# A change to a kernel

A Trainium2 kernel in raw Bass for eight cores. Each change is traced through the code before it is run; then its result is given, and at the end why.

## The inputs

From the reference program:

~~~python
kernel_name = 'mk_prb_d1_jaxref_1024_b3e958'
def setup_inputs(seed: int = 0):
    np.random.seed(seed)
    _w = jnp.asarray
    def _L0_attn_setup():
        import jax, jax.numpy as jnp
        import numpy as np
        EMBED_DIM = 1024
        NUM_HEADS = 16
        HEAD_DIM = EMBED_DIM // NUM_HEADS
        key = jax.random.key(seed)
        k1, k2, k3 = jax.random.split(key, 3)
        B, S, E = (2, 2048, EMBED_DIM)
        x = jax.random.normal(k1, (B, S, E), dtype=jnp.float32)
        w_qkv = jax.random.normal(k2, (3 * E, E), dtype=jnp.float32) * (1.0 / np.sqrt(E))
        w_out = jax.random.normal(k3, (E, E), dtype=jnp.float32) * (1.0 / np.sqrt(E))
        return {'x': x, 'w_qkv': w_qkv, 'w_out': w_out}
    _L0_attn_in = _L0_attn_setup()
    def _L0_ffn_setup():
        import jax, jax.numpy as jnp
        import numpy as np
        B, S, D, H, E, K = (4, 2048, 1024, 4096, 4, 2)
        key = jax.random.key(seed)
        ks = jax.random.split(key, 7)
        s1 = 1.0 / np.sqrt(D)
        s2 = 1.0 / np.sqrt(H)
        return {'x': jax.random.normal(ks[0], (B, S, D), jnp.float32), 'w1': jax.random.uniform(ks[1], (E, D, H), jnp.float32, -s1, s1), 'b1': jax.random.uniform(ks[2], (E, H), jnp.float32, -s1, s1), 'w2': jax.random.uniform(ks[3], (E, H, D), jnp.float32, -s2, s2), 'b2': jax.random.uniform(ks[4], (E, D), jnp.float32, -s2, s2), 'wr': jax.random.uniform(ks[5], (D, E), jnp.float32, -s1, s1), 'br': jax.random.uniform(ks[6], (E,), jnp.float32, -s1, s1)}
    _L0_ffn_in = _L0_ffn_setup()
    _d = {
        "L0_attn_x": _L0_attn_in["x"],
        "L0_attn_w_qkv": _L0_attn_in["w_qkv"],
        "L0_attn_w_out": _L0_attn_in["w_out"],
        "L0_ffn_w1": _L0_ffn_in["w1"],
        "L0_ffn_b1": _L0_ffn_in["b1"],
        "L0_ffn_w2": _L0_ffn_in["w2"],
        "L0_ffn_b2": _L0_ffn_in["b2"],
        "L0_ffn_wr": _L0_ffn_in["wr"],
        "L0_ffn_br": _L0_ffn_in["br"],
    }
    _x0 = _d["L0_attn_x"]
    _d["L0_attn_x"] = jax.random.normal(jax.random.fold_in(jax.random.key(seed), 1), (8, 2048, 1024), dtype=_x0.dtype)
    del _x0
    return _d
~~~

## The kernel

This version passes the check below. Parts that the changes do not touch are left out, as marked.

~~~python
import contextlib
import numpy as np
import concourse.bass as bass
import concourse.mybir as mybir
from concourse.bass_utils import run_bass_kernel_spmd
F32 = mybir.dt.float32
BF16 = mybir.dt.bfloat16
I32 = mybir.dt.int32
AF = mybir.ActivationFunctionType
ALU = mybir.AluOpType
AX = mybir.AxisListType
S = 2048
D = 1024
NE = 4
HID = 4096
NTS = 16
NDC = 8
NPAIR = 8
PITCH = 1152
FULL = 1024
CAP = 1088
ENGINES = ("sync", "gpsimd", "tensor", "vector", "scalar")
class _Plan:
    def __init__(self):
        self.blocks = [{e: [] for e in ENGINES}]
        self.conds = {}
    def brk(self, cond=None):
        self.blocks.append({e: [] for e in ENGINES})
        if cond is not None:
            self.conds[len(self.blocks) - 1] = cond
    def emit(self, eng, fn):
        self.blocks[-1][eng].append(fn)
    def choose(self, cond, arms):
        def two(e, eng, a, b):
            with e.If(cond(eng)):
                for f in a:
                    f(e)
            with e.Else():
                for f in b:
                    f(e)
        for eng in ENGINES:
            a, b = arms[0][eng], arms[1][eng]
            self.emit(eng, lambda e, eng=eng, a=a, b=b: two(e, eng, a, b))
# ... lines 44 to 48 left out
            def body(e, ops):
                if cond is None:
                    for f in ops:
                        f(e)
                else:
                    with e.If(cond(e)):
                        for f in ops:
                            f(e)
# ... lines 57 to 62 left out
def build_nc():
    nc = bass.Bass("TRN2", target_bir_lowering=False)
    x_h = nc.dram_tensor("x", [S, D], F32, kind="ExternalInput")
    wqk_h = nc.dram_tensor("wqk", [NPAIR, 128, 2048], F32, kind="ExternalInput")
    wv_h = nc.dram_tensor("wv", [2, 128, 4096], F32, kind="ExternalInput")
    wo_h = nc.dram_tensor("wo", [128, 8192], F32, kind="ExternalInput")
    w1_h = nc.dram_tensor("w1", [NE, D, HID], F32, kind="ExternalInput")
    b1_h = nc.dram_tensor("b1", [NE, HID], F32, kind="ExternalInput")
    w2_h = nc.dram_tensor("w2", [NE, HID, D], F32, kind="ExternalInput")
    b2_h = nc.dram_tensor("b2", [NE, D], F32, kind="ExternalInput")
    wr_h = nc.dram_tensor("wrt", [NE, D], F32, kind="ExternalInput")
    br_h = nc.dram_tensor("br", [NE], F32, kind="ExternalInput")
    y_h = nc.dram_tensor("y", [S, D], F32, kind="ExternalOutput")
    xn_h = nc.dram_tensor("xn_tm", [S, D], BF16, kind="Internal")
    base = (nc.sbuf_base + 31) // 32 * 32
    def at(name, shape, dt, off):
        return nc.alloc_sbuf_tensor_at(name, shape, dt, offset=base + off)
    top = [0]
    def small(name, shape, dt=F32):
        size = 2 if dt == BF16 else 4
        for s in shape[1:]:
            size *= s
        t = at(name, shape, dt, top[0])
        top[0] += (size + 31) // 32 * 32
        return t
    ident = small("ident", [128, 128])
    tri = small("tri", [128, 128])
    onesq = small("onesq", [128, 128])
    b1_sb = small("b1_sb", [128, 128])
    hfake = small("hfake", [128, 128], BF16)
# ... lines 93 to 101 left out
    br_bc = small("br_bc", [128, 4])
# ... lines 103 to 110 left out
    b1st = at("b1st", [32, 512], F32, top[0])
# ... lines 112 to 144 left out
    SMALL = 14080
    assert top[0] <= SMALL, top[0]
    o_xn, o_v, o_g, o_qk = SMALL, SMALL + 32768, SMALL + 65536, SMALL + 81920
    o_p = o_qk + 16384
    o_cat = o_p + 24576
    o_wv = o_cat + 32768
    o_wp = o_wv + 16384
    o_xg = o_wp + 8192
    xn_fm = at("xn_fm", [128, NDC * S], BF16, o_xn)
    v_sb = at("v_sb", [128, NTS * NPAIR * 192], BF16, o_v)
    q_sb = [at(f"q{i}", [128, S], BF16, o_qk + 8192 * i) for i in range(2)]
    k_sb = [at(f"k{i}", [128, S], BF16, o_qk + 4096 + 8192 * i) for i in range(2)]
    p_sb = [at(f"p{i}", [128, 1024], BF16, o_p + 2048 * i) for i in range(3)]
    rcp = at("rcp", [128, 512], F32, o_p + 6144)
    usb = [at(f"usb{i}", [128, 1024], F32, o) for i, o in enumerate((o_wv, o_p + 16384, o_qk))]
    coefT = at("coefT", [128, S], BF16, o_p + 20480)
    cat = at("cat", [128, NPAIR * S], BF16, o_cat)
    wv = [at(f"wv{i}", [128, 4096], BF16, o_wv + 8192 * i) for i in range(2)]
    wo = at("wo_sb", [128, 8192], BF16, o_wv)
    wp = [at(f"wp{i}", [128, 2048], BF16, o_wp + 4096 * i) for i in range(2)]
    wr_bc = at("wr_bc", [128, 4096], F32, o_xg)
    junk = at("junk", [128, 1024], BF16, o_xg + 16384)
    ohB = at("ohB", [128, 64 * 80], BF16, o_xg)
    ohA = [at(f"ohA{i}", [128, 2048], BF16, o_xg + 10240 + 4096 * i) for i in range(2)]
    xt_off = [o_wv + 8192 + 4096 * t for t in range(2)] + [o_p + 4096 * t for t in range(6)] + \
        [o_cat + 4096 * t for t in range(8)]
    xt = [at(f"xt{t}", [128, 2048], F32, xt_off[t]) if t % 2 == 0 else None for t in range(NTS)]
    xr = [at(f"xr{i}", [128, 1024], F32, o) for i, o in
          enumerate((o_wp, o_wp + 4096, o_p + 16384))]
    w1b = [at(f"w1b{i}", [128, 4096], BF16, o_xn + 8192 * i) for i in range(4)]
    h_sb = at("h_sb", [128, 16 * PITCH], BF16, o_v)
    gacc = at("gacc", [128, 1024], F32, o_v + 36864)
    c8 = at("c8", [8, 1024], F32, o_p + 16384)
    cst = at("cst", [128, 1024], BF16, o_wp + 6144)
    dst4 = [at(f"dst{i}", [128, 1024], F32, o_cat + 36864 + 4096 * i) for i in range(4)]
    gw = at("gw", [128, 4096], BF16, o_v + 40960)
    w2b = [at(f"w2b{i}", [128, 4096], BF16, o_qk + 8192 * i) for i in range(4)]
    yacc = at("yacc", [128, 9 * 1024], F32, o_cat)
    xg = at("xg", [128, 8 * PITCH], BF16, o_xg)
    xstA = [at(f"xstA{i}", [128, 1024], BF16, o_p + 8192 + 2048 * i) for i in range(4)]
    xstB = [at(f"xstB{i}", [128, 1024], BF16, o_cat + 36864 + 2048 * i) for i in range(9)]
    assert o_xg + 18432 <= nc.sbuf_top - base, (o_xg + 18432, nc.sbuf_top - base)
    def xtile(ts):
        return xt[ts - ts % 2][:, (ts % 2) * 1024:(ts % 2 + 1) * 1024]
    P01 = nc.alloc_psum_tensor("P01", [128, 1024], F32)
    P23 = nc.alloc_psum_tensor("P23", [128, 1024], F32)
    P45 = nc.alloc_psum_tensor("P45", [128, 1024], F32)
    P67 = nc.alloc_psum_tensor("P67", [128, 1024], F32)
    SB = [P01, P23]
    FB = [P67[:, 0:512], P67[:, 512:1024]]
    ctx = contextlib.ExitStack()
    names = ["SX", "SWR", "SWO", "SXN", "SB2", "ST", "SV", "SS", "SG", "SXT", "SGW"]
    for pre, n in (("SXD", 8), ("SWV", 2), ("SWQ", 2), ("SXR", 3), ("SY", 3), ("SA", 2),
                   ("SGA", 9), ("SWA", 4), ("SWB", 4), ("SCD", 4), ("SAH", 4)):
        names += [f"{pre}{i}" for i in range(n)]
    sem = {n: ctx.enter_context(nc.semaphore(n)) for n in names}
    C = {n: 0 for n in sem}
    P = _Plan()
    def W(eng, s, v):
        if v > 0:
            P.emit(eng, lambda e, s=s, v=v: e.wait_ge(sem[s], v))
    def I(eng, s, fn, n=1):
        if n >= 16 and C[s] > 0:
            W(eng, s, C[s])
        C[s] += n
        v = C[s]
        P.emit(eng, lambda e, fn=fn, s=s, n=n: fn(e).then_inc(sem[s], n))
        return v
    def E(eng, fn):
        P.emit(eng, fn)
    def VD(fn):
        E("vector", fn)
        E("vector", lambda v: v.drain())
    for j in range(8):
        I("sync", f"SXD{j}", lambda e, j=j: e.dma_start(
            xt[2 * j][:].rearrange("p (t d) -> p t d", d=1024),
            x_h.ap()[j * 256:(j + 1) * 256, :].rearrange("(t p) d -> p t d", p=128)), 16)
        if j == 0:
            v_b1 = I("sync", "SX", lambda e: e.dma_start(
                b1st[:].rearrange("r (k c) -> r k c", k=4),
                b1_h.ap().rearrange("k (r c) -> r k c", r=32)), 16)
            v_wr = I("sync", "SX", lambda e: e.dma_start(
                wr_bc[0:1, :], wr_h.ap().rearrange("(a k) d -> a (k d)", a=1)), 16)
            v_br = I("sync", "SWR", lambda e: e.dma_start(
                br_bc[:], bass.AP(br_h, 0, [[0, 128], [1, 4]])), 16)
    v_wq = {}
    def load_wqk(hp):
        v_wq[hp] = I("gpsimd", f"SWQ{hp % 2}", lambda g: g.dma_start(wp[hp % 2][:], wqk_h.ap()[hp]), 16)
    def load_wv(i):
        I("gpsimd", f"SWV{i}", lambda g: g.dma_start(wv[i][:], wv_h.ap()[i]), 16)
    def _consts1(g):
        g.memset(ident[:], 1.0)
        g.memset(onesq[:], 1.0)
        g.memset(identb[:], 1.0)
        g.memset(ceps[:], 1e-5)
# ... lines 240 to 243 left out
        g.drain()
        g.affine_select(out=ident[:], in_=ident[:], compare_op=ALU.is_equal,
                        fill=0.0, base=0, pattern=[[-1, 128]], channel_multiplier=1)
        return g.affine_select(out=identb[:], in_=identb[:], compare_op=ALU.is_equal,
                               fill=0.0, base=0, pattern=[[-1, 128]], channel_multiplier=1)
    def _consts2(g):
# ... lines 250 to 258 left out
        g.tensor_copy(iotb[:], iot_i[:])
        for e_ in range(NE):
            g.memset(sel[:, e_ * 8 + e_:e_ * 8 + e_ + 1], 1.0 / 32.0)
        g.affine_select(out=tri[:], in_=tri[:], compare_op=ALU.is_gt, fill=0.0,
# ... lines 263 to 266 left out
                        pattern=[[1, 4], [-1, 4]], channel_multiplier=0)
        return g.affine_select(out=tri_bf[:], in_=tri_bf[:], compare_op=ALU.is_ge, fill=0.0,
                               base=0, pattern=[[1, 128]], channel_multiplier=-1)
    v_c1 = I("gpsimd", "SG", _consts1)
    load_wv(0)
    load_wqk(0)
    v_c2 = I("gpsimd", "SG", _consts2)
    W("scalar", "SG", v_c1)
    W("tensor", "SG", v_c1)
    W("tensor", "SX", v_b1)
    v_tr = 0
    for e_ in range(NE):
        v_tr = I("tensor", "ST", lambda t, e_=e_: t.transpose(
            P45[0:128, e_ * 32:(e_ + 1) * 32], b1st[0:32, e_ * 128:(e_ + 1) * 128], ident[0:32, 0:32]))
    W("scalar", "ST", v_tr)
    v_b1c = I("scalar", "SS", lambda s: s.activation(b1_sb[:], P45[:, 0:128], AF.Identity))
    W("tensor", "SX", v_wr)
    v_wb = {}
    for c in range(8):
        bank = (P45, P67)[c // 2 % 2][:, c % 2 * 512:(c % 2 + 1) * 512]
        if c == 0:
            W("tensor", "SS", v_b1c)
        if c >= 4:
            W("tensor", "SS", v_wb[c - 4])
        v_t = I("tensor", "ST", lambda t, c=c, bank=bank: t.matmul(
            bank, onesq[0:1, :], wr_bc[0:1, c * 512:(c + 1) * 512], start=True, stop=True))
        W("scalar", "ST", v_t)
        v_wb[c] = I("scalar", "SS", lambda s, c=c, bank=bank: s.activation(
            wr_bc[:, c * 512:(c + 1) * 512], bank, AF.Identity))
    W("scalar", "SS", v_b1c)
    v_hf = I("scalar", "SS", lambda s: s.activation(hfake[:], b1_sb[:], AF.Gelu))
    guard = [("SS", v_wb[6]), ("SS", v_wb[7])]
    bank_i = [0]
    trg = [("ST", 0), ("ST", 0)]
    xn_ev = {}
    v_xn = {}
    v_xst = {}
    v_tr = {}
    k_ev, q_ev, v_ev = {}, {}, {}
    done = set()
    mv3 = mv[:].rearrange("p (t c) -> p t c", c=2)
    def group(key, pre, mms, evict):
        def gen():
            b = bank_i[0] % 2
            bank_i[0] += 1
            W("tensor", *guard[b])
            for s, v in pre():
                W("tensor", s, v)
            for i, fn in enumerate(mms):
                f = lambda t, fn=fn: fn(t, FB[b])
                if i + 1 < len(mms):
                    E("tensor", f)
                else:
                    guard[b] = evict(FB[b], I("tensor", "ST", f))
                    done.add(key)
                yield
        return gen()
    def qk_group(hp, tt, isq, eng="vector"):
        w = wp[hp % 2]
        dst = (q_sb if isq else k_sb)[hp % 2]
        o = 0 if isq else 128
        def pre():
            return [(f"SWQ{hp % 2}", v_wq[hp])] + [xn_ev[ts] for ts in range(tt * 4, tt * 4 + 4)]
        mms = [lambda t, bank, dc=dc: t.matmul(
            bank, w[:, dc * 256 + o:dc * 256 + o + 128],
            xn_fm[:, dc * S + tt * 512:dc * S + (tt + 1) * 512],
            start=(dc == 0), stop=(dc == NDC - 1)) for dc in range(NDC)]
        def evict(bank, v):
            W("vector", "ST", v)
            e = I("vector", "SV", lambda d: d.tensor_copy(dst[:, tt * 512:(tt + 1) * 512], bank))
            (q_ev if isq else k_ev)[(hp, tt)] = ("SV", e)
            return ("SV", e)
        return group(("q" if isq else "k", hp, tt), pre, mms, evict)
    def v_group(half, ts, on_act):
        def pre():
            return [(f"SWV{half}", 16), xn_ev[ts]]
        mms = [lambda t, bank, dc=dc: t.matmul(
            bank, xn_fm[:, dc * S + ts * 128:dc * S + (ts + 1) * 128],
            wv[half][:, dc * 512:(dc + 1) * 512],
            start=(dc == 0), stop=(dc == NDC - 1)) for dc in range(NDC)]
        def evict(bank, v):
            dst = bass.AP(v_sb, (ts * NPAIR + half * 4) * 192,
                          [[NTS * NPAIR * 192, 128], [192, 4], [128, 2], [1, 64]])
            src = bank.rearrange("p (g h c) -> p g h c", g=4, h=2)
            if on_act:
                W("scalar", "ST", v)
                r = ("SS", I("scalar", "SS", lambda s: s.activation(dst, src, AF.Identity)))
            else:
                W("vector", "ST", v)
                r = ("SV", I("vector", "SV", lambda d: d.tensor_copy(dst, src)))
            v_ev[(half, ts)] = r
            return r
        return group(("v", half, ts), pre, mms, evict)
    def run_all(g):
        for _ in g:
            pass
    def logit(ts, k, half):
        if (ts, k, half) == (0, 0, 0):
            W("vector", "SS", v_wb[7])
            W("vector", "SWR", C["SWR"])
            W("vector", "SG", v_c2)
        if half == 0:
            E("vector", lambda v: v.drain())
        E("vector", lambda v: v.scalar_tensor_tensor(
            junk[:, half * 512:(half + 1) * 512], xtile(ts)[:, half * 512:(half + 1) * 512], mv[:, 2 * ts:2 * ts + 1],
            wr_bc[:, k * 1024 + half * 512:k * 1024 + (half + 1) * 512],
            ALU.subtract, ALU.mult,
            accum_out=lraw[:, half * 64 + ts * 4 + k:half * 64 + ts * 4 + k + 1]))
    xnb = [at(f"xnb{i}", [128, 1024], BF16, o_qk + 8192 + 2048 * i) for i in range(4)]
    def norm_stats(j):
        W("vector", f"SXD{j}", 16)
        for ts in (2 * j, 2 * j + 1):
            for h in range(2):
                E("vector", lambda v, ts=ts, h=h: v.bn_stats(
                    bst[:, (ts % 4) * 12 + h * 6:(ts % 4) * 12 + h * 6 + 6],
                    xtile(ts)[:, h * 512:(h + 1) * 512]))
        E("vector", lambda v: v.drain())
        v_mv = 0
        for ts in (2 * j, 2 * j + 1):
            v_mv = I("vector", "SV", lambda v, ts=ts: v.bn_aggr(
                mv[:, 2 * ts:2 * ts + 2],
                bst[:, (ts % 4) * 12:(ts % 4) * 12 + 12].rearrange("p (h c) -> p h c", c=6)))
        sl = slice(2 * j, 2 * j + 2)
        E("vector", lambda v: v.drain())
        v_ng = I("vector", "SV", lambda v: v.tensor_scalar_mul(nmr_a[:, sl], mv3[:, sl, 0], -1.0))
        W("scalar", "SV", v_mv)
        E("scalar", lambda s: s.activation(std_a[:, sl], mv3[:, sl, 1], AF.Ln, bias=ceps[:, 0:1]))
        E("scalar", lambda s: s.drain())
        v_r = I("scalar", "SS", lambda s: s.activation(
            r_a[:, sl], std_a[:, sl], AF.Exp, scale=cm05[:, 0:1]))
        W("gpsimd", "SS", v_r)
        W("gpsimd", "SV", v_ng)
        return I("gpsimd", "SG", lambda g: g.tensor_tensor(
            nmr_a[:, sl], nmr_a[:, sl], r_a[:, sl], ALU.mult))
    def norm_rows(ts, v_nm):
        W("scalar", "SG", v_nm)
        if ts >= 4:
            W("scalar", "ST", v_tr[ts - 4])
            W("scalar", "SXN", 16 * (ts - 3))
        v_xn[ts] = I("scalar", "SS", lambda s: s.activation(
            xnb[ts % 4][:], xtile(ts), AF.Identity, bias=nmr_a[:, ts:ts + 1], scale=r_a[:, ts:ts + 1]))
        W("sync", "SS", v_xn[ts])
        if ts >= 1:
            W("sync", "SXN", C["SXN"])
        C["SXN"] += 16
        E("sync", lambda e: e.dma_start(
            xn_h.ap()[ts * 128:(ts + 1) * 128, :], xnb[ts % 4][:]).then_inc(sem["SXN"], 16))
    def transpose_in(ts):
        tb = SB[ts % 2]
        W("tensor", "SS", v_xn[ts])
        W("tensor", *trg[ts % 2])
        for dc in range(NDC):
            fn = (lambda t, dc=dc: t.matmul(
                tb[:, dc * 128:(dc + 1) * 128], xnb[ts % 4][:, dc * 128:(dc + 1) * 128],
                identb[:], start=True, stop=True))
            if dc < NDC - 1:
                E("tensor", fn)
            else:
                v_tr[ts] = I("tensor", "ST", fn)
    def transpose_out(ts):
        eng = "vector" if ts % 2 == 0 else "scalar"
        W(eng, "ST", v_tr[ts])
        dst = bass.AP(xn_fm, ts * 128, [[NDC * S, 128], [S, NDC], [1, 128]])
        src = SB[ts % 2][:].rearrange("p (c t) -> p c t", t=128)
        if ts % 2 == 0:
            xn_ev[ts] = ("SV", I("vector", "SV", lambda v: v.tensor_copy(dst, src)))
        else:
            xn_ev[ts] = ("SS", I("scalar", "SS", lambda s: s.activation(dst, src, AF.Identity)))
        trg[ts % 2] = xn_ev[ts]
    first_logits = [(ts, k, half) for ts in (0, 1, 2, 3, 8) for k in range(NE) for half in range(2)]
    for j in range(10):
        if j < 8:
            v_nm = norm_stats(j)
        if 1 <= j <= 8:
            transpose_out(2 * j - 2)
            transpose_out(2 * j - 1)
        if j < 8:
            norm_rows(2 * j, v_nm)
            norm_rows(2 * j + 1, v_nm)
            if j == 6:
                load_wqk(1)
        if j >= 2:
            for ts in (2 * j - 4, 2 * j - 3):
                run_all(v_group(0, ts, True))
            if j % 2 == 1:
                run_all(qk_group(0, (j - 3) // 2, False))
                run_all(qk_group(0, (j - 3) // 2, True))
        if j < 8:
            transpose_in(2 * j)
            transpose_in(2 * j + 1)
        for _ in range((0, 0, 4, 5, 5, 5, 5, 5, 5, 6)[j]):
            logit(*first_logits.pop(0))
        if j == 5:
            E("vector", lambda v: v.drain())
            v_t01 = I("vector", "SV", lambda v: v.memset(cnt[:, 0:1], 0.0))
            W("gpsimd", "SV", v_t01)
            load_wv(1)
    steps = [(hp, qt, kb) for hp in range(NPAIR) for qt in range(4) for kb in range(4 * qt + 4)]
    n_st = len(steps)
    v_qk, v_exp, v_msk, v_av = {}, {}, {}, {}
    v_mult = {}
    last_u = [("SV", C["SV"])] * 2
    u_read = [("SG", C["SG"])]
    pend, later = [], []
    W("scalar", "SV", C["SV"])
    W("scalar", "SG", v_c2)
    W("tensor", "SG", v_c2)
    W("vector", "SG", v_c2)
    W("vector", "SXN", C["SXN"])
    def geom(i):
        hp, qt, kb = steps[i]
        jd = max(kb - 4 * qt, 0)
        return hp, qt, kb, 128 * jd, 512 - 128 * jd
    def need(key):
        while key not in done:
            fill(1)
    def emit_qk(i):
        hp, qt, kb, qo, n = geom(i)
        need(("k", hp, kb // 4))
        need(("q", hp, qt))
        sb = SB[i % 2]
        if i >= 2:
# ... lines 489 to 506 left out
        hp, qt, kb, qo, n = geom(i)
# ... lines 508 to 519 left out
    def emit_av(i):
        hp, qt, kb, qo, n = geom(i)
# ... lines 522 to 525 left out
        half = hp // 4
        need(("v", half, kb))
        W("tensor", *v_ev[(half, kb)])
        st, sp = kb == 0, kb == 4 * qt + 3
        p = p_sb[i % 3]
        o = (kb * NPAIR + hp) * 192
        for h in range(2):
            fn = (lambda t, h=h: t.matmul(
                P45[:, h * 512 + qo:(h + 1) * 512], v_sb[:, o + h * 64:o + h * 64 + 128],
                p[:, h * 512:h * 512 + n], start=st, stop=sp))
            if kb == 0:
                W("tensor", *last_u[h])
            if h == 0:
                E("tensor", fn)
            else:
                v_av[i] = I("tensor", "ST", fn)
        if sp:
            u = usb[0 if hp < 4 else 1 if hp < NPAIR - 1 else 2]
            W("vector", "ST", v_av[i])
            W("vector", *u_read[0])
            for h in range(2):
                last_u[h] = ("SV", I("vector", "SV", lambda v, h=h: v.tensor_copy(
                    u[:, h * 512:(h + 1) * 512], P45[:, h * 512:(h + 1) * 512])))
            pend.append(lambda: normalise(hp, qt, u, last_u[1]))
    def normalise(hp, qt, u, copied):
        W("scalar", *copied)
        W("scalar", *u_read[0])
        E("scalar", lambda s: s.activation(rcp[0:64, :], u[64:128, 0:512], AF.Ln))
        v_ln = I("scalar", "SS", lambda s: s.activation(rcp[64:128, :], u[0:64, 512:1024], AF.Ln))
        W("scalar", "SS", v_ln)
        v_rx = I("scalar", "SS", lambda s: s.activation(rcp[:], rcp[:], AF.Exp, scale=cneg1[:, 0:1]))
        eng, s = ("gpsimd", "SG") if hp < 3 else ("vector", "SV")
        def times():
            W(eng, "SS", v_rx)
            W(eng, *copied)
            for h in range(2):
                r = slice(h * 64, h * 64 + 64)
                v_mult[(hp, qt)] = (s, I(eng, s, lambda e, r=r, h=h: e.tensor_tensor(
                    cat[r, hp * S + qt * 512:hp * S + (qt + 1) * 512],
                    u[r, h * 512:(h + 1) * 512], rcp[r, :], ALU.mult)))
            u_read[0] = v_mult[(hp, qt)]
# ... lines 567 to 569 left out
    def fill(n):
        while n > 0 and fq:
            try:
                next(fq[0])
                popped[0] += 1
                n -= 1
            except StopIteration:
                fq.pop(0)
        assert n <= 0 or not fq
    dveq = []
    for ts in (9, 10, 11, 12, 13, 14, 15, 4, 5, 6, 7):
# ... lines 581 to 585 left out
    def r_logits():
        E("vector", lambda v: v.drain())
        VD(lambda v: v.tensor_tensor(lgt[:], lraw[:, 0:64], lraw[:, 64:128], ALU.add))
        VD(lambda v: v.tensor_tensor(lgt3, lgt3, bass.AP(r_a, 0, [[16, 128], [1, 16], [0, 4]]), ALU.mult))
        VD(lambda v: v.tensor_tensor(lgt3, lgt3, bass.AP(br_bc, 0, [[4, 128], [0, 16], [1, 4]]), ALU.add))
    def r_max():
        VD(lambda v: v.tensor_reduce(m1a[:], lgt3, AX.X, ALU.max))
        v_d = I("vector", "SV", lambda v: v.tensor_tensor(
            g2a[:].rearrange("p (t k) -> p t k", k=4), lgt3,
            bass.AP(m1a, 0, [[16, 128], [1, 16], [0, 4]]), ALU.subtract))
        W("scalar", "SV", v_d)
        rt["ex"] = I("scalar", "SS", lambda s: s.activation(exa[:], g2a[:], AF.Exp))
# ... lines 598 to 601 left out
    def r_cmp():
        E("vector", lambda v: v.tensor_tensor(cmpa4, l_j, l_e, ALU.is_gt))
        VD(lambda v: v.tensor_tensor(cmpb4, l_j, l_e, ALU.is_equal))
        VD(lambda v: v.tensor_tensor(cmpb4, cmpb4, bass.AP(lowt, 0, [[16, 128], [0, 16], [4, 4], [1, 4]]),
                                     ALU.mult))
        VD(lambda v: v.tensor_tensor(cmpa[:], cmpa[:], cmpb[:], ALU.add))
    def r_mask():
        VD(lambda v: v.tensor_reduce(cnt[:], cmpa[:].rearrange("p (q j) -> p q j", j=4), AX.X, ALU.add))
        VD(lambda v: v.tensor_single_scalar(mask2[:], cnt[:], 1.5, ALU.is_le))
    def r_gate():
        W("vector", "SS", rt["ex"])
        VD(lambda v: v.tensor_tensor(g2a[:], exa[:], mask2[:], ALU.mult))
        VD(lambda v: v.tensor_reduce(Sa[:], g2a[:].rearrange("p (t k) -> p t k", k=4), AX.X, ALU.add))
        VD(lambda v: v.reciprocal(rSa[:], Sa[:]))
    def r_gate2():
        VD(lambda v: v.tensor_tensor(
            agate[:].rearrange("p (t k) -> p t k", k=4), g2a[:].rearrange("p (t k) -> p t k", k=4),
            bass.AP(rSa, 0, [[16, 128], [1, 16], [0, 4]]), ALU.mult))
        coef3 = coef[:].rearrange("p (t k) -> p t k", k=8)
        E("vector", lambda v: v.memset(coef3[:, :, 4:8], 1.0))
        E("vector", lambda v: v.memset(coefT[:], 0.0))
        rt["coef"] = I("vector", "SV", lambda v: v.tensor_scalar(
            coef3[:, :, 0:4], agate[:].rearrange("p (t k) -> p t k", k=4), -1.0, 1.0, ALU.mult, ALU.add))
        fq.insert(1 if fq else 0, rank_group())
# ... lines 626 to 642 left out
    def r_cum():
        E("vector", lambda v: v.drain())
        E("vector", lambda v: v.tensor_copy(tid_f[:], tid_i[:]))
        VD(lambda v: v.tensor_copy(cumA[:], totf[:]))
        bufs = [cumA, cumB]
        for lev in range(4):
            d = 4 << lev
            src, dst = bufs[lev % 2], bufs[(lev + 1) % 2]
            E("vector", lambda v, src=src, dst=dst, d=d: v.tensor_copy(dst[:, 0:d], src[:, 0:d]))
            VD(lambda v, src=src, dst=dst, d=d: v.tensor_tensor(
                dst[:, d:64], src[:, d:64], src[:, 0:64 - d], ALU.add))
# ... lines 654 to 669 left out
    def r_pos():
        VD(lambda v: v.tensor_copy(posi[:], posf[:]))
        VD(lambda v: v.tensor_single_scalar(posi[:], posi[:], 7, ALU.arith_shift_right))
        VD(lambda v: v.tensor_copy(hib[:], posi[:]))
        VD(lambda v: v.scalar_tensor_tensor(lob[:], hib[:], -128.0, posf[:], ALU.mult, ALU.add))
        for tt in range(4):
            fq.insert(1 if fq else 0, coef_group(tt))
    def r_hot():
        W("vector", "SG", v_c2)
        VD(lambda v: v.tensor_tensor(
            hot[:].rearrange("p (q t) -> p q t", t=16), bass.AP(hib, 0, [[64, 128], [1, 64], [0, 16]]),
            bass.AP(iotb, 0, [[128, 128], [0, 64], [1, 16]]), ALU.is_equal))
    def r_split():
        VD(lambda v: v.tensor_copy(g1b[:], agate[:]))
        VD(lambda v: v.tensor_tensor(cumA[:], agate[:], g1b[:], ALU.subtract))
        VD(lambda v: v.tensor_copy(g2b[:], cumA[:]))
        VD(lambda v: v.tensor_tensor(cumB[:], cumA[:], g2b[:], ALU.subtract))
        VD(lambda v: v.tensor_copy(g3b[:], cumB[:]))
# ... lines 688 to 702 left out
    def r_low(e_, k):
        if k == 0:
            E("vector", lambda v: v.drain())
            if e_ >= 2:
                need(("oh", e_ - 2))
                W("vector", "ST", v_oh[e_ - 2])
        rt[("low", e_)] = I("vector", "SV", lambda v: v.tensor_tensor(
            ohA[e_ % 2][:, k * 512:(k + 1) * 512].rearrange("p (s m) -> p s m", m=128),
            bass.AP(iotb, 0, [[128, 128], [0, 4], [1, 128]]),
            bass.AP(lob, k * 16 + e_, [[64, 128], [4, 4], [0, 128]]), ALU.is_equal))
        if k == 3:
            fq.insert(1 if fq else 0, oh_group(e_))
    def oh_group(e_):
        def pre():
            return [("SV", rt[("low", e_)])]
        mms = [lambda t, bank, ts=ts: t.matmul(
            bank[:, 0:80], ohA[e_ % 2][:, ts * 128:(ts + 1) * 128],
            ohB[:, (ts * 4 + e_) * 80:(ts * 4 + e_ + 1) * 80],
            start=(ts == 0), stop=(ts == 15)) for ts in range(16)]
        def evict(bank, v):
            v_oh[e_] = v
            W("vector", "ST", v)
            E("vector", lambda d: d.drain())
            VD(lambda d: d.tensor_copy(cmpa[:, 0:80], bank[:, 0:80]))
            E("vector", lambda d: d.scalar_tensor_tensor(
                cmpa[:, 80:96], cmpa[:, 16:32], 128.0, cmpa[:, 0:16], ALU.mult, ALU.add))
            VD(lambda d: d.tensor_tensor(cmpa[:, 96:112], cmpa[:, 32:48], cmpa[:, 48:64], ALU.add))
            E("vector", lambda d: d.tensor_copy(idx_sb[:, e_ * 16:(e_ + 1) * 16], cmpa[:, 80:96]))
            VD(lambda d: d.tensor_tensor(
                gate_sb[:, e_ * 16:(e_ + 1) * 16], cmpa[:, 96:112], cmpa[:, 64:80], ALU.add))
            for r in (0, 64):
                rt["idx"] = I("vector", "SV", lambda d, r=r: d.tensor_copy(
                    gateh[r:r + 64, e_:e_ + 1], gate_sb[0:64, e_ * 16 + 8:e_ * 16 + 9]))
            return ("SV", rt["idx"])
        return group(("oh", e_), pre, mms, evict)
    def coef_group(tt):
        def gen():
            b = bank_i[0] % 2
# ... lines 741 to 761 left out
    def load_xr(ts):
        b = ts % 3
        if ts >= 3:
            W("sync", f"SY{b}", v_yst[ts - 3])
        v_xr[ts] = I("sync", f"SXR{b}", lambda e: e.dma_start(
            xr[b][:], x_h.ap()[ts * 128:(ts + 1) * 128, :]), 16)
    def store_y(ts, e):
        W("sync", "SV", e)
        v_yst[ts] = I("sync", f"SY{ts % 3}", lambda s: s.dma_start(
            y_h.ap()[ts * 128:(ts + 1) * 128, :], xr[ts % 3][:]), 16)
        if ts + 3 < NTS:
            load_xr(ts + 3)
    def o_group(ts, half):
        def pre():
            return [("SWO", 16), v_mult[(NPAIR - 1, ts // 4)]]
        mms = [lambda t, bank, ec=ec: t.matmul(
            bank, cat[:, ec * S + ts * 128:ec * S + (ts + 1) * 128],
            wo[:, ec * 1024 + half * 512:ec * 1024 + (half + 1) * 512],
            start=(ec == 0), stop=(ec == NDC - 1)) for ec in range(NDC)]
        def evict(bank, v):
            if half == 0:
                W("vector", f"SXR{ts % 3}", v_xr[ts])
            W("vector", "ST", v)
            e = I("vector", "SV", lambda d: d.tensor_tensor(
                xr[ts % 3][:, half * 512:(half + 1) * 512], bank,
                xr[ts % 3][:, half * 512:(half + 1) * 512], ALU.add))
            if half == 1:
                store_y(ts, e)
            return ("SV", e)
        return group(("o", ts, half), pre, mms, evict)
    w1v, w2v, xgv = {}, {}, {}
    def emit_w1(step, b):
        e_, u = divmod(step, 2)
        w1v[(step, b)] = I("gpsimd", f"SWA{b}", lambda g: g.dma_start(
            w1b[b][:].rearrange("p (dc hh) -> p dc hh", hh=512),
            w1_h.ap()[e_, :, u * 2048 + b * 512:u * 2048 + (b + 1) * 512]
            .rearrange("(dc p) hh -> p dc hh", p=128)), 16)
    def emit_w2(step, b):
        e_, u = divmod(step, 2)
        r0 = u * 2048 + b * 512
        w2v[(step, b)] = I("gpsimd", f"SWB{b}", lambda g: g.dma_start(
            w2b[b][:].rearrange("p (hc d2) -> p hc d2", d2=1024),
            w2_h.ap()[e_, r0:r0 + 512, :].rearrange("(hc p) d2 -> p hc d2", p=128)), 16)
    def gather(q, t, buf, free=0):
        W("gpsimd", "SXT", free)
        W("gpsimd", *u_read[0])
        return I("gpsimd", f"SGA{t}", lambda g: g.indirect_dma_start(
            buf[:], None, xn_h.ap(), bass.IndirectOffsetOnAxis(idx_sb[:, q:q + 1], 0)), 16)
    def transpose_rows(t, buf, v_ga):
        W("sync", f"SGA{t}", v_ga)
        C["SXT"] += 16
        E("sync", lambda s: s.dma_start_transpose(
            bass.AP(xg, t * 128, [[8 * PITCH, 128], [PITCH, 8], [1, 128]]), buf[:]).then_inc(sem["SXT"], 16))
    ne_reg = {}
    pair_fill = {hp: [] for hp in range(NPAIR)}
    for hp in range(NPAIR - 1):
        a = []
        for tt in range(4):
            a += [qk_group(hp + 1, tt, False), qk_group(hp + 1, tt, True)]
        if hp < 4:
            vs = [v_group(1, ts, False) for ts in range(4 * hp, 4 * hp + 4)]
            a = [x for pr in zip(a[0::2], a[1::2], vs) for x in pr]
        pair_fill[hp] = [(x, 8) for x in a]
    def cost(i):
        hp, qt, kb, qo, n = geom(i)
        return 0.14 + 2 * n * 0.00095 + (2.0 if kb == 0 else 0.0)
    emit_qk(0)
    emit_qk(1)
    emit_exp(0)
    dacc = 0.0
    first_rows = list(range(9))
    o_early = [[0, 1], [2, 3], [4]]
    for i in range(n_st):
        hp, qt, kb = steps[i]
        if qt == 0 and kb == 0:
            while fq and hp > 0:
                fill(1)
            fq.extend(g for g, _ in pair_fill[hp])
            tot = sum(u for _, u in pair_fill[hp])
            cum, csum_ = 0.0, sum(cost(k) for k in range(i, i + 40))
            popped[0] = 0
            if hp < NPAIR - 2:
                W("gpsimd", "ST", C["ST"])
                load_wqk(hp + 2)
            if hp == NPAIR - 1:
                W("gpsimd", "ST", C["ST"])
        if hp == 4 and qt == 0 and kb == 3:
            W("gpsimd", "ST", C["ST"])
            W("gpsimd", *u_read[0])
            I("gpsimd", "SWO", lambda g: g.dma_start(wo[:], wo_h.ap()), 16)
        if i + 2 < n_st:
            emit_qk(i + 2)
        if i + 1 < n_st:
            emit_exp(i + 1)
        while later:
            later.pop(0)()
        while pend:
            pend.pop(0)()
        cum += cost(i)
        if hp < NPAIR - 1:
            fill(max(0, int(round(tot * min(1.0, cum / (0.92 * csum_)))) - popped[0]))
        else:
            fill(3 if kb else 10)
        if hp == NPAIR - 1 and qt and kb == 3:
            fq.extend(o_group(ts, half) for ts in o_early[qt - 1] for half in range(2))
        dacc += 1.25
        while dacc >= 1.0:
# ... lines 869 to 909 left out
    PH = [P45[:, 0:512], P45[:, 512:1024], P67[:, 0:512], P67[:, 512:1024]]
    PY = [P01, P23]
    WIDE = ([(t * 128, 128) for t in (0, 1, 2, 3)] + [(FULL, 64)] + [(t * 128, 128) for t in (4, 5, 6, 7)],
            [(0, 363), (363, 363), (726, 362)])
    EVEN = ([(t * 128, 128) for t in range(8)], [(0, 512), (512, 512)])
    def ffn(slot0, ntiles, first):
        state = {"h": 0, "y": 0, "c": 0, "gw": 0, "gwn": 0, "ts": 0}
        geluv, evict, hblk, ylast, gel = {}, {}, {}, {}, {}
        def tile_q(e_, t):
            return e_ * 16 + slot0 // 128 + t
        def gathers(e_):
            return {t: gather(tile_q(e_, t), t, xstB[t], C["SXT"]) for t in range(ntiles)}
        def transposes(e_, v_ga):
            for t in range(ntiles):
                transpose_rows(t, xstB[t], v_ga[t])
            xgv[e_] = C["SXT"]
        def scatter(e_, t, v_st, part=0):
            W("gpsimd", "SV", v_st)
            if t == 0 and e_ > 0:
                W("gpsimd", "SA0", C["SA0"])
                W("gpsimd", "SA1", C["SA1"])
            if part:
                r = slice(64 * part - 64, 64 * part)
                I("gpsimd", f"SAH{e_}", lambda g: g.indirect_dma_start(
                    y_h.ap(), bass.IndirectOffsetOnAxis(idx_sb[0:64, e_ * 16 + 8:e_ * 16 + 9], 0),
                    yacc[r, t * 1024:(t + 1) * 1024], None, compute_op=ALU.add), 16)
                return
            if t == 0 and e_ == 3:
                for k in range(4):
                    W("gpsimd", f"SCD{k}", C[f"SCD{k}"])
            q = tile_q(e_, t)
            I("gpsimd", "SA%d" % (t % 2), lambda g: g.indirect_dma_start(
                y_h.ap(), bass.IndirectOffsetOnAxis(idx_sb[:, q:q + 1], 0),
                yacc[:, t * 1024:(t + 1) * 1024], None, compute_op=ALU.add), 16)
        def emit_h(step, cols):
            e_, u = divmod(step, 2)
            if u == 0:
                W("tensor", "SXT", xgv[e_])
            for hc in range(16):
                b = hc // 4
                if hc % 4 == 0:
                    W("tensor", f"SWA{b}", w1v[(step, b)])
                v_g = 0
                for o, n in cols:
                    i = state["h"]
                    state["h"] += 1
                    bank = PH[i % 4]
                    if i - 4 in geluv:
                        W("tensor", "SS", geluv[i - 4])
                    for dc in range(NDC):
                        fn = (lambda t, b=b, hc=hc, dc=dc, o=o, n=n, bank=bank: t.matmul(
                            bank[:, 0:n],
                            w1b[b][:, dc * 512 + (hc % 4) * 128:dc * 512 + (hc % 4 + 1) * 128],
                            xg[:, dc * PITCH + o:dc * PITCH + o + n],
                            start=(dc == 0), stop=(dc == NDC - 1)))
                        if dc == NDC - 1:
                            v_g = I("tensor", "ST", fn)
                        else:
                            E("tensor", fn)
                    W("scalar", "ST", v_g)
                    col = e_ * 32 + u * 16 + hc
                    geluv[i] = I("scalar", "SS", lambda s, hc=hc, o=o, n=n, bank=bank, col=col: s.activation(
                        h_sb[:, hc * PITCH + o:hc * PITCH + o + n],
                        bank[:, 0:n], AF.Gelu, bias=b1_sb[:, col:col + 1]))
                    gel[(step, hc)] = geluv[i]
                if hc % 4 == 3:
                    hblk[(step, b)] = v_g
                if first and step == 6 and hc % 2 and state["ts"] < NTS:
                    dense()
                if first and step == 0 and o_late:
                    o_tile(o_late.pop(0))
                if first and step == 0 and hc % 4 == 1:
                    W("gpsimd", "ST", v_g)
                    W("gpsimd", *u_read[0])
                    emit_w2(0, hc // 4)
        def py_next():
            i = state["y"]
            if i - 2 in evict:
                W("tensor", "SV", evict[i - 2])
            state["y"] += 1
            return i, PY[i % 2]
        def g_rows(mms, add=False):
            i, pt = py_next()
            v_g = 0
# ... lines 994 to 1044 left out
        def c_init():
            for b in range(3):
                W("vector", f"SY{b}", C[f"SY{b}"])
            E("vector", lambda v: v.memset(cst[:], 0.0))
            v_c8 = I("vector", "SV", lambda v: v.memset(c8[:], 0.0))
            W("sync", "SV", v_c8)
            I("sync", "SB2", lambda e: e.dma_start(c8[4:8, :], b2_h.ap()), 16)
            for b in range(3):
                W("gpsimd", f"SY{b}", C[f"SY{b}"])
        def load_gw():
            c = state["gwn"]
            if c == 8:
                return
            state["gwn"] += 1
            W("gpsimd", "ST", state["gw"])
            state["gwv"] = I("gpsimd", "SGW", lambda g: g.dma_start(
                gw[:].rearrange("p (hc d) -> p hc d", d=1024),
                w2_h.ap()[NE - 1, c * 512:(c + 1) * 512, :]
                .rearrange("(hc p) d -> p hc d", p=128)), 16)
        def c_final():
            E("vector", lambda v: v.drain())
            VD(lambda v: v.tensor_copy(cst[0:8, :], c8[:]))
            E("vector", lambda v: v.tensor_tensor(cst[32:40, :], c8[:], cst[0:8, :], ALU.subtract))
            state["cst"] = I("vector", "SV", lambda v: v.tensor_copy(cst[64:72, :], cst[0:8, :]))
            W("vector", "SXT", C["SXT"])
# ... lines 1070 to 1173 left out
        def either(e_):
# ... lines 1175 to 1188 left out
            for s in C:
# ... lines 1190 to 1192 left out
                for arm, c in zip(arms, counts):
                    if c[s] < C[s]:
                        eng = {"ST": "tensor", "SS": "scalar", "SV": "vector"}[s]
                        arm[eng].append(lambda e, s=s, n=C[s] - c[s]: e.drain().then_inc(sem[s], n))
            P.choose(lambda eng: ne_reg[eng][e_] > FULL, arms)
            state["h"] = state["y"] = 0
# ... lines 1199 to 1210 left out
        for e_ in range(NE):
# ... lines 1212 to 1220 left out
    for e_ in range(NE):
# ... lines 1222 to 1226 left out
_CACHE = {}
# ... lines 1228 to 1254 left out
~~~

## The check

Each version is built for the chip and then run in the instruction-level simulator with its race detector on. The run must end, and the outputs must be finite and agree with the reference within bounds. A version can fail by a data race, a semaphore race, a deadlock, NaN or inf, wrong values, a read of memory that it has not written, or a refusal by the build. The simulator fills memory that was never written with NaN and refuses most reads of bytes that still belong to an earlier tile.

## Change 1, to the kernel above

~~~diff
--- before.py
+++ after.py
@@ -193,7 +193,7 @@
     SB = [P01, P23]
     FB = [P67[:, 0:512], P67[:, 512:1024]]
     ctx = contextlib.ExitStack()
-    names = ["SX", "SWR", "SWO", "SXN", "SB2", "ST", "SV", "SS", "SG", "SXT", "SGW"]
+    names = ["SX", "SWR", "SWO", "SXN", "SWRB", "SB2", "ST", "SV", "SS", "SG", "SXT", "SGW"]
     for pre, n in (("SXD", 8), ("SWV", 2), ("SWQ", 2), ("SXR", 3), ("SY", 3), ("SA", 2),
                    ("SGA", 9), ("SWA", 4), ("SWB", 4), ("SCD", 4), ("SAH", 4)):
         names += [f"{pre}{i}" for i in range(n)]
@@ -219,14 +219,13 @@
         I("sync", f"SXD{j}", lambda e, j=j: e.dma_start(
             xt[2 * j][:].rearrange("p (t d) -> p t d", d=1024),
             x_h.ap()[j * 256:(j + 1) * 256, :].rearrange("(t p) d -> p t d", p=128)), 16)
-        if j == 0:
-            v_b1 = I("sync", "SX", lambda e: e.dma_start(
-                b1st[:].rearrange("r (k c) -> r k c", k=4),
-                b1_h.ap().rearrange("k (r c) -> r k c", r=32)), 16)
-            v_wr = I("sync", "SX", lambda e: e.dma_start(
-                wr_bc[0:1, :], wr_h.ap().rearrange("(a k) d -> a (k d)", a=1)), 16)
-            v_br = I("sync", "SWR", lambda e: e.dma_start(
-                br_bc[:], bass.AP(br_h, 0, [[0, 128], [1, 4]])), 16)
+    v_b1 = I("sync", "SX", lambda e: e.dma_start(
+        b1st[:].rearrange("r (k c) -> r k c", k=4),
+        b1_h.ap().rearrange("k (r c) -> r k c", r=32)), 16)
+    v_br = I("sync", "SWR", lambda e: e.dma_start(
+        br_bc[:], bass.AP(br_h, 0, [[0, 128], [1, 4]])), 16)
+    v_wr = I("sync", "SWRB", lambda e: e.dma_start(
+        wr_bc[:], bass.AP(wr_h, 0, [[0, 128], [1, 4096]])), 16)
     v_wq = {}
     def load_wqk(hp):
         v_wq[hp] = I("gpsimd", f"SWQ{hp % 2}", lambda g: g.dma_start(wp[hp % 2][:], wqk_h.ap()[hp]), 16)
@@ -273,29 +272,15 @@
     v_c2 = I("gpsimd", "SG", _consts2)
     W("scalar", "SG", v_c1)
     W("tensor", "SG", v_c1)
-    W("tensor", "SX", v_b1)
-    v_tr = 0
-    for e_ in range(NE):
-        v_tr = I("tensor", "ST", lambda t, e_=e_: t.transpose(
-            P45[0:128, e_ * 32:(e_ + 1) * 32], b1st[0:32, e_ * 128:(e_ + 1) * 128], ident[0:32, 0:32]))
-    W("scalar", "ST", v_tr)
-    v_b1c = I("scalar", "SS", lambda s: s.activation(b1_sb[:], P45[:, 0:128], AF.Identity))
-    W("tensor", "SX", v_wr)
-    v_wb = {}
-    for c in range(8):
-        bank = (P45, P67)[c // 2 % 2][:, c % 2 * 512:(c % 2 + 1) * 512]
-        if c == 0:
-            W("tensor", "SS", v_b1c)
-        if c >= 4:
-            W("tensor", "SS", v_wb[c - 4])
-        v_t = I("tensor", "ST", lambda t, c=c, bank=bank: t.matmul(
-            bank, onesq[0:1, :], wr_bc[0:1, c * 512:(c + 1) * 512], start=True, stop=True))
+    def bias_columns():
+        W("tensor", "SX", v_b1)
+        v_t = 0
+        for e_ in range(NE):
+            v_t = I("tensor", "ST", lambda t, e_=e_: t.transpose(
+                P45[0:128, e_ * 32:(e_ + 1) * 32], b1st[0:32, e_ * 128:(e_ + 1) * 128], ident[0:32, 0:32]))
         W("scalar", "ST", v_t)
-        v_wb[c] = I("scalar", "SS", lambda s, c=c, bank=bank: s.activation(
-            wr_bc[:, c * 512:(c + 1) * 512], bank, AF.Identity))
-    W("scalar", "SS", v_b1c)
-    v_hf = I("scalar", "SS", lambda s: s.activation(hfake[:], b1_sb[:], AF.Gelu))
-    guard = [("SS", v_wb[6]), ("SS", v_wb[7])]
+        return I("scalar", "SS", lambda s: s.activation(b1_sb[:], P45[:, 0:128], AF.Identity))
+    guard = [("SS", 0), ("SS", 0)]
     bank_i = [0]
     trg = [("ST", 0), ("ST", 0)]
     xn_ev = {}
@@ -362,7 +347,7 @@
             pass
     def logit(ts, k, half):
         if (ts, k, half) == (0, 0, 0):
-            W("vector", "SS", v_wb[7])
+            W("vector", "SWRB", v_wr)
             W("vector", "SWR", C["SWR"])
             W("vector", "SG", v_c2)
         if half == 0:
@@ -434,10 +419,9 @@
             xn_ev[ts] = ("SS", I("scalar", "SS", lambda s: s.activation(dst, src, AF.Identity)))
         trg[ts % 2] = xn_ev[ts]
     first_logits = [(ts, k, half) for ts in (0, 1, 2, 3, 8) for k in range(NE) for half in range(2)]
-    for j in range(10):
-        if j < 8:
-            v_nm = norm_stats(j)
-        if 1 <= j <= 8:
+    v_nm = norm_stats(0)
+    for j in range(9):
+        if j >= 1:
             transpose_out(2 * j - 2)
             transpose_out(2 * j - 1)
         if j < 8:
@@ -445,27 +429,30 @@
             norm_rows(2 * j + 1, v_nm)
             if j == 6:
                 load_wqk(1)
-        if j >= 2:
+        if j < 7:
+            v_nm = norm_stats(j + 1)
+        for _ in range((0, 0, 0, 6, 7, 7, 7, 7, 6)[j]):
+            logit(*first_logits.pop(0))
+        if 2 <= j < 8:
             for ts in (2 * j - 4, 2 * j - 3):
                 run_all(v_group(0, ts, True))
-            if j % 2 == 1:
+            if j % 2 == 1 and j < 7:
                 run_all(qk_group(0, (j - 3) // 2, False))
                 run_all(qk_group(0, (j - 3) // 2, True))
         if j < 8:
             transpose_in(2 * j)
             transpose_in(2 * j + 1)
-        for _ in range((0, 0, 4, 5, 5, 5, 5, 5, 5, 6)[j]):
-            logit(*first_logits.pop(0))
         if j == 5:
             E("vector", lambda v: v.drain())
             v_t01 = I("vector", "SV", lambda v: v.memset(cnt[:, 0:1], 0.0))
             W("gpsimd", "SV", v_t01)
             load_wv(1)
+    v_b1c = bias_columns()
     steps = [(hp, qt, kb) for hp in range(NPAIR) for qt in range(4) for kb in range(4 * qt + 4)]
     n_st = len(steps)
     v_qk, v_exp, v_msk, v_av = {}, {}, {}, {}
     v_mult = {}
-    last_u = [("SV", C["SV"])] * 2
+    last_u = [("SS", v_b1c)] * 2
     u_read = [("SG", C["SG"])]
     pend, later = [], []
     W("scalar", "SV", C["SV"])
@@ -818,9 +805,15 @@
         a = []
         for tt in range(4):
             a += [qk_group(hp + 1, tt, False), qk_group(hp + 1, tt, True)]
-        if hp < 4:
-            vs = [v_group(1, ts, False) for ts in range(4 * hp, 4 * hp + 4)]
-            a = [x for pr in zip(a[0::2], a[1::2], vs) for x in pr]
+        if 1 <= hp <= 3:
+            vs = [v_group(1, ts, False) for ts in ((), range(0, 5), range(5, 10), range(10, 16))[hp]]
+            a = [x for q in range(4) for x in a[2 * q:2 * q + 2] + vs[q:q + 1]] + vs[4:]
+        if hp == 0:
+            late = []
+            for ts in range(12, 16):
+                late.append(v_group(0, ts, False))
+            a = [qk_group(0, 2, False), qk_group(0, 2, True), late[0], late[1], qk_group(0, 3, False),
+                 qk_group(0, 3, True), late[2], late[3]] + a
         pair_fill[hp] = [(x, 8) for x in a]
     def cost(i):
         hp, qt, kb, qo, n = geom(i)
@@ -943,6 +936,8 @@
                 yacc[:, t * 1024:(t + 1) * 1024], None, compute_op=ALU.add), 16)
         def emit_h(step, cols):
             e_, u = divmod(step, 2)
+            if first and step == 0:
+                E("scalar", lambda s: s.activation(hfake[:], b1_sb[:], AF.Gelu))
             if u == 0:
                 W("tensor", "SXT", xgv[e_])
             for hc in range(16):
~~~

### Trace

**1. Hunks, in order.**
- `names` gains semaphore `SWRB`.
- The router row load becomes a 128-partition broadcast DMA into `wr_bc` on `SWRB`. The `b1st` and `br_bc` loads move after the eight x loads.
- The `b1st` transposes into P45 and their copy move into `bias_columns`. The `onesq` matmuls through P45/P67, their copies, the early Gelu and `v_wb` go. `guard` becomes ("SS", 0) twice.
- The first logit waits `SWRB`.
- The norm loop has nine trips. `norm_stats` runs one ahead, and the logit counts become 0,0,0,6,7,7,7,7,6.
- v groups of half 0 run only for ts 0..11 and q/k groups only for tt 0 and 1.
- `bias_columns()` follows the loop. `last_u` starts at ("SS", v_b1c) instead of ("SV", C["SV"]).
- `pair_fill[0]` gets q/k of tt 2 and 3 and `v_group(0, 12..15)`. Half 1 is spread over hp 1..3.
- `emit_h` runs one Gelu into `hfake`.

**2. Router load.** `bass.AP(wr_h, 0, [[0, 128], [1, 4096]])` repeats only its source. The Trainium skill's DMA page allows a repeated source; only a repeated destination is a hazard. The destination is 16384 bytes at o_xg, and `junk` starts at o_xg + 16384, so they touch without overlap. The reader is vector, after `W("vector", "SWRB", v_wr)` with value 16. Closed.

**3. Logit count.** `first_logits` has 5 × 4 × 2 = 40 entries. 6+7+7+7+7+6 = 40. The first at j=3 needs ts 0. ts 8 is taken by entries 33..40: 6+7+7+7 = 27 after j=6, 34 after j=7, and `norm_stats(4)` ran at j=3. Closed.

**4. Stats one ahead.** `bst` uses (ts % 4) slots. Writer and reader are both vector with drains between. `norm_rows(2j, v_nm)` takes the `v_nm` set in trip j-1, before it is rebound. Closed.

**5. Guards of zero.** `W` skips v = 0. FB is P67, and with the broadcast matmuls gone nothing uses P67 before the first v group. Closed.

**6. P45.** `bias_columns` writes P45 and scalar reads it. The first AV matmul has `W("tensor", *last_u[h])`, which is `SS` at v_b1c. Closed by that line.

**7. Does `b1st` survive until after the loop?** It sits at `top[0]` without advancing it, so smalls allocated afterwards may share its 2048 bytes. Those allocations are left out, so this stays undecided.

**8. P01 and P23 at the start of attention.** `transpose_out(14)` reads P01 on vector and `transpose_out(15)` reads P23 on scalar, both in trip 8. Previously the tensor queue waited `xn_ev[14]` and `xn_ev[15]` through the tt = 3 q/k groups before `emit_qk(0)`. Now no printed tensor wait before `emit_qk(0)` covers them: `transpose_in(15)` waits `v_xn[15]` and `xn_ev[13]`, and `W("tensor", "SG", v_c2)` is an early value. Part of `emit_qk` after `if i >= 2:` is left out and could carry a wait for i < 2. This is a suspicion, not settled.

**9. Late v groups: what still holds `wv[0]`?** `v_group(0, ts)` reads `wv[half][:, dc*512:(dc+1)*512]`, with `wv[0]` at o_wv, 8192 bytes. `usb` has its first buffer at o_wv too: [128, 1024] F32, bytes 0..4095. Those are exactly the dc 0..3 weights. In the old order all sixteen half-0 groups ran before attention, so the overlay was free. The new order has four still queued.

**10. When is `usb[0]` first written?** `u = usb[0 if hp < 4 ...]` at `sp`, i.e. kb == 4*qt+3. The first is step 3 (hp 0, qt 0, kb 3). Vector waits `v_av[3]` and `u_read[0]`, then copies P45 into `u`, bytes 0..2047 and 2048..4095. It waits for no late group.

**11. When do the late groups read?** The hp 0 list is q/k of tt 2 (16 units), late[0], late[1], q/k of tt 3, late[2], late[3], then eight more: 16 groups, tot = 128.
- Costs of qt 0: 3.11, 0.87, 0.63, 0.38, sum 4.99.
- qt 1 to 3 give about 9.4, 13.9 and 18.4, so csum_ is about 46.7 and 0.92 of it 42.9.
- Trip 0 fills about 9 units. Trip 3 reaches about 15, still inside the tt = 2 q/k groups.
- Trip 4 has cum 8.1 and reaches about 24: all of late[0].

`need(("v", 0, kb))` does not pull them forward, since kb is at most 3 in qt 0. late[0] therefore comes after step 3 in the fill schedule, and late[2], late[3] much later still.

**12. Is there an order between the copy and late[0]?** The call site of `emit_av` is left out. If AV(3) comes in trip 3 or at the end of trip 4, the tensor waits printed before late[0] are its bank guard (a group two earlier, evicted around trip 0), `SWV0` at 16 and `xn_ev[12]`. None covers the SV value of the step 3 copy. The copy's SV value is waited on tensor by `W("tensor", *last_u[h])` at AV(4), likely emitted after that fill. Vector writes bytes 0..4095 of `wv[0]` while PE may read them: an unordered write and read.

**13. If an unseen wait ordered late[0].** Two shapes remain. Write before read leaves fp32 attention sums where bf16 weights are read. For late[2] and late[3], reads also meet later `usb[0]` copies at qt 1 and qt 2. Those copies wait `v_av`, which covers only groups issued earlier on tensor, so a group issued after a copy's AV and before the next `last_u` wait again has no order with the copy. The overlay breaks under any placement, and the unordered form recurs.

**14. Remaining places.** Half 1 has 5+5+6 = 16 groups in hp 1..3, done before hp 4. `wv[1]` at o_wv + 8192 is outside `usb[0]`. The `wo` load comes at hp 4. The `hfake` Gelu on scalar reads `b1_sb`, whose write scalar's own later wait on `v_ln` covers. Fine.

**15. Weighing.** The fault that printed lines carry is `usb[0]` laid over `wv[0]` while `v_group(0, 12..15)` is still queued. The vector copy and the PE weight read have no wait between them, so the race detector should meet it before values are compared. The P01/P23 reuse, if real, is also a data race and would come sooner. Wrong values or NaN come second. The forecast is a data race.

Verdict before the run: it fails with a data race (chance of passing: 4 in 100).

### Result

The version failed with a data race.

~~~text
RaceCondition: Single-core race (core 0)
READ(wp0_118) without proper synchronization with prior op WRITE(wp0_118) that updates SWQ0 to 32, but this READ only waited on SWQ0 >= 16. The prior op is SDMA packets on SWDGE queue 0 (qPoolDynamic) engines 0,1,2,3,4,5,6,7,8,9,10,11,12,13,14,15 (#4 on engine 0).
Prior Instruction I-602 :  PL DMACopy out=[dt.bfloat16@wp0_118_set:[[2048, 128], [1, 2048]]] in=[dt.float32@wqk_set+524288:[[2048, 128], [1, 2048]]] queue=qPoolDynamic mode=Copy oob_is_err=True cce_op=AluOpType.bypass single_packet=False ant_dge_precooked=False  update:S[SWQ0]+=16
Current Instruction I-2141 :  PE Matmult out=[dt.float32@P67_set:[[1024, 128], [1, 512]]] in=[dt.bfloat16@xn_fm_100_set+1024:[[16384, 128], [1, 512]], dt.bfloat16@wp0_118_set+128:[[2048, 128], [1, 128]]] start_tensor_calc=True stop_tensor_calc=False tile_size=(128, 128) tile_position=(0, 0) 
~~~

## Trying a fix

`I-2141` reads `wp0` at offset 128 and `xn_fm` at offset 1024: the first matmul of `qk_group(0, 2, False)`. Its `pre` waits `SWQ0` for `v_wq[0]`, 16. The other side, `I-602`, is `load_wqk(2)`, which raises `SWQ0` to 32 and is emitted in the first trip of hp 0. Its wait on `C["ST"]` covers only groups already emitted. The new `pair_fill[0]` queues the hp 0 q/k groups of tt 2 and 3 behind that load, so they could read the weights of hp 2. Waiting for 32 would give wrong weights; the load must come later. At qt 3, kb 0 `need(("q", 0, 3))` has already emitted all of them. Steps 9 to 12 found the same slip in `wv[0]`: late v groups must precede the step 3 copy into `usb[0]`. Step 8's missing wait is also supplied.

~~~diff
--- before.py
+++ after.py
@@ -512,4 +512,6 @@
             W("tensor", "SS", v_exp[i])
         half = hp // 4
+        if i == 3:
+            need(("v", 0, 15))
         need(("v", half, kb))
         W("tensor", *v_ev[(half, kb)])
@@ -813,10 +815,12 @@
             for ts in range(12, 16):
                 late.append(v_group(0, ts, False))
-            a = [qk_group(0, 2, False), qk_group(0, 2, True), late[0], late[1], qk_group(0, 3, False),
-                 qk_group(0, 3, True), late[2], late[3]] + a
+            a = late + [qk_group(0, 2, False), qk_group(0, 2, True), qk_group(0, 3, False),
+                        qk_group(0, 3, True)] + a
         pair_fill[hp] = [(x, 8) for x in a]
     def cost(i):
         hp, qt, kb, qo, n = geom(i)
         return 0.14 + 2 * n * 0.00095 + (2.0 if kb == 0 else 0.0)
+    W("tensor", *trg[0])
+    W("tensor", *trg[1])
     emit_qk(0)
     emit_qk(1)
@@ -834,9 +838,12 @@
             cum, csum_ = 0.0, sum(cost(k) for k in range(i, i + 40))
             popped[0] = 0
-            if hp < NPAIR - 2:
+            if 0 < hp < NPAIR - 2:
                 W("gpsimd", "ST", C["ST"])
                 load_wqk(hp + 2)
             if hp == NPAIR - 1:
                 W("gpsimd", "ST", C["ST"])
+        if hp == 0 and qt == 3 and kb == 0:
+            W("gpsimd", "ST", C["ST"])
+            load_wqk(2)
         if hp == 4 and qt == 0 and kb == 3:
             W("gpsimd", "ST", C["ST"])
~~~

The moved load waits for every matmul that reads the hp 0 weights, and its 32 is still set before hp 1 queues its groups. The four late v groups now precede AV(3), so the vector wait on `v_av[3]` covers their reads of `wv[0]`. All new waits name counts already emitted, so no deadlock is expected. The left-out allocations and the router work moved against the fill order are the remaining risk. Chance of passing: 80 in 100.

The patched version passed the check.

The pass confirms the later load. It proves neither the early v groups nor the two `trg` waits singly, and the patched version was not run on a chip. "Step 8's missing wait" overstates: step 8 left it open, since part of `emit_qk` is left out. The patch cures the fault. It gives up the load's overlap with `qt` 0 to 2 and draws 32 filler units before AV(3). The printed lines show no other place to mend.

## Why change 1 failed

The deciding rule is in the code: a wait on `C["ST"]` orders only the tensor work counted when the wait is emitted. Before the change, all pair 0 groups were emitted in the norm loop, so that count covered them.

A likely second fault, which no run reported, would break the same rule: `v_av[3]` covers a read of `wv[0]` only if that read was emitted earlier on tensor.

The Trainium skill's overview says that engines synchronise only through semaphores. A chip could therefore replace pair 0's weights while they are still needed.

The trace in hindsight. Right outcome, wrong cause. Step 12 decided it, on `usb[0]` over `wv[0]`, with the `emit_av` call site left out. The reported pair was never examined, though step 11 listed the q/k groups of tt 2 and tt 3.

Step 12 is false for AV(3) at the end of trip 4. The fill of trip 4 has by then emitted late[0], so the copy's wait on `v_av[3]` covers its reads. In that case late[1], which starts in trip 5, would be the unordered reader.

Step 13 is false on late[2] and late[3] at qt 2. They end at unit 64, cum about 21.5, while qt 2 runs from about 14.4 to 28.3. Its copy follows both and waits on ST.

Step 15's "should meet it before values are compared" names a race that the message did not report. That second fault is likely real, and the patched version closes it by emitting all late groups before AV(3).

Step 7 concerns lines that the patch leaves alone, and the simulator found no race there. On step 8, the patched version adds waits at that place, and the first message did not name P01 or P23.

To carry over. When groups are moved behind a prefetch into a reused buffer, list every queued reader of the old contents and check that the prefetch's wait count was taken after they were emitted, or that another wait orders the prefetch after them.
